# A change to a kernel

A Trainium2 kernel in raw Bass. Each change is traced through the code before it is run; then its result is given, and at the end why.

## The inputs

The reference program's inputs, by name, type and shape:

~~~text
x: float32 [1, 2048, 256]
ctx_2048: float32 [1, 1601, 512]
mask_S_fk1: float32 [2048]
mask_S_fk0: float32 [2048]
L0_xattn_Wq: float32 [256, 1024]
L0_xattn_Wk: float32 [512, 1024]
L0_xattn_Wv: float32 [512, 1024]
L0_xattn_Wo: float32 [1024, 256]
L0_xattn_bo: float32 [256]
L0_xattn_token_indices_A: int32 [2]
L0_xattn_token_indices_B: int32 [2]
L1_xattn_wq: float32 [256, 256]
L1_xattn_wk: float32 [512, 64]
L1_xattn_wv: float32 [512, 64]
L1_xattn_wo: float32 [256, 256]
L1_xattn_norm_w: float32 [256]
L2_xattn_Wq: float32 [256, 1024]
L2_xattn_Wk: float32 [512, 1024]
L2_xattn_Wv: float32 [512, 1024]
L2_xattn_Wo: float32 [1024, 256]
L2_xattn_bo: float32 [256]
L2_xattn_token_indices_A: int32 [2]
L2_xattn_token_indices_B: int32 [2]
L3_xattn_Wq: float32 [256, 1024]
L3_xattn_Wk: float32 [512, 1024]
L3_xattn_Wv: float32 [512, 1024]
L3_xattn_Wo: float32 [1024, 256]
L3_xattn_bo: float32 [256]
L3_xattn_token_indices_A: int32 [2]
L3_xattn_token_indices_B: int32 [2]
~~~

## The kernel

This version passes the check below. Parts that the changes do not touch are left out, as marked.

~~~python
from contextlib import ExitStack
import numpy as np
import concourse.bass as bass
from concourse import mybir
from concourse.alu_op_type import AluOpType as ALU
F32 = mybir.dt.float32
F32R = mybir.dt.float32r
I32 = mybir.dt.int32
ACT = mybir.ActivationFunctionType
AX = mybir.AxisListType
P128 = 128
BIG, HEADS, D = 3, 16, 64
GROUPS, D1 = 4, 16
ROUNDS = HEADS // GROUPS
NQ, NK, C, CC = 2048, 1601, 256, 512
PAIRS = HEADS // 2
QT, KT = NQ // P128, -(-NK // P128)
KREST = NK - (KT - 1) * P128
KP = NK + 1
KCH = [(0, 402), (402, 400), (802, 400), (1202, 400)]
JQ = NQ // 512
CT, CCT = C // P128, CC // P128
SUNITS = QT * len(KCH)
# ... lines 24 to 27 left out
QD = 32
# ... lines 29 to 39 left out
def rows_of(t):
    return KREST if t == KT - 1 else P128
# ... lines 42 to 82 left out
def ring_order():
    out = []
    for l in range(BIG):
        first = l * HEADS
        for q in range(QITEMS):
            out += [("s", first, i) for i in q_tiles(q)]
            if q == ROW_ITEM:
                out.append(("m", first, 0))
        for h in range(HEADS):
            for g in range(STEPS):
                for u in range(len(units(h, g))):
                    if takes_row(h, g, u):
                        out.append(("m", first + h + 1, 0))
                    if o_item(h, g, u) is not None:
                        out.append(("o", l * PAIRS + (h - 3) // 2, o_item(h, g, u)))
                    ahead, tiles = s_tiles(h, g, u)
                    out += [("s", first + h + ahead, i) for i in tiles]
                if takes_sums(h, g):
                    out.append(("z", first + h - 1, 0))
# ... lines 102 to 105 left out
RING_AT = {k: i for i, k in enumerate(RING)}
# ... lines 107 to 110 left out
def before_order():
    out = [("x", i, 0) for i in range(QT // 2)] + [("c", t, 0) for t in range(KT)]
    out += [("k", m, c) for m in range(2) for c in range(4)] + [("g", i, 0) for i in range(4)]
    for qd in range(QUADS):
        out += [("v", qd, t) for t in range(KT)]
        out += [("k", 2 + 4 * qd + i, c) for i in range(4) for c in range(4)]
    return out
def group_order():
    out = [("q", 0, j) for j in range(JQ)] + [("s", 0, i) for i in range(SUNITS)] + [("m", 0, 0)]
    for h in range(HEADS):
        for g in range(STEPS):
            for u in range(len(units(h, g))):
                if takes_row(h, g, u):
                    out.append(("m", h + 1, 0))
                if group_o_item(h, g, u) is not None:
                    out.append(("o", h // GROUPS - 1, group_o_item(h, g, u)))
                if group_q_item(h, g, u) is not None:
                    out.append(("q", h // GROUPS + 1, group_q_item(h, g, u)))
                ahead, tiles = s_tiles(h, g, u)
                out += [("s", h + ahead, i) for i in tiles]
            if takes_sums(h, g):
                out.append(("z", h - 1, 0))
    return out + [("z", HEADS - 1, 0)] + [("o", ROUNDS - 1, i) for i in range(8)]
GRING = group_order()
GRING_AT = {k: i for i, k in enumerate(GRING)}
# ... lines 136 to 139 left out
BEFORE = before_order()
BEFORE_AT = {k: i for i, k in enumerate(BEFORE)}
def attention_layers(nc, a):
    with ExitStack() as ctx:
        base = 16512
        def at(name, shape, offset, dt=F32):
            return nc.alloc_sbuf_tensor_at(name, shape, dt, offset=offset)
        def sem(name):
            return ctx.enter_context(nc.semaphore(name))
# ... lines 149 to 154 left out
        mpart = [at(f"mpart{b}", [128, QT, len(KCH)], o + 1536 + 256 * b) for b in range(2)]
# ... lines 156 to 182 left out
        P = at("P", [128, NP, JQ, 512], o)
# ... lines 184 to 186 left out
        PG = [at(f"PG{i}", [128, 512], o + 2048 * i) for i in range(NP * JQ)]
# ... lines 188 to 190 left out
        acc = [at(f"acc{b}", [128, JQ, 512], o + 8192 * b) for b in range(2)]
        wqh = at("wqh", [128, PAIRS, CT, 128], o, F32R)
        wql = at("wql", [128, PAIRS, CT, 128], o + 8192, F32R)
        xq = at("xq", [128, CT, NQ], o)
        o += 16384
        staging = [o + 4096 * i for i in range(5)] + staging
        stq = [at(f"stq{i}", [128, 2, 512], b, F32R) for i, b in enumerate(staging)]
        stw = [at(f"stw{i}", [128, 512], b) for i, b in enumerate(staging)]
        On = at("On", [128, NQ], o)
        o += 8192
        Oraw = at("Oraw", [128, 2, 512], o)
        Zs = at("Zs", [128, 512], o + 4096)
        R4 = at("R4", [128, 512], o + 6144)
        Z2 = at("Z2", [128, 2, 512], o + 4096)
        R = at("R", [128, 2, 512], o + 8192)
        o += 12288
        wo = [at(f"wo{b}", [128, C], o + 1024 * b) for b in range(2)]
        o += 2048
        o = main
        ch = at("ch", [128, CCT, KP], o, F32R)
        o += 25632
        cl = at("cl", [128, CCT, KP], o, F32R)
        o += 25632
        skh = [at(f"skh{b}", [128, KP], o + 12864 * b, F32R) for b in range(2)]
        skl = [at(f"skl{b}", [128, KP], o + 12864 * b + 6432, F32R) for b in range(2)]
        o += 2 * 12864
        wq_raw = [at(f"wq_raw{b}", [128, CT, 128], o + 1024 * b) for b in range(2)]
        wqs_h = [at(f"wqs_h{b}", [128, CT, 128], o + 2048 + 1024 * b, F32R) for b in range(2)]
        wqs_l = [at(f"wqs_l{b}", [128, CT, 128], o + 4096 + 1024 * b, F32R) for b in range(2)]
        o += 6144
        x_land = [at(f"x_land{i}", [128, QT // 2, C], o + 8192 * i) for i in range(2)]
        vt = at("vt", [128, KP], o)
        o += 16384
        c_land = at("c_land", [128, KT, CC], o)
        key, hit, hit2 = (at(n, [NROWS, KP], o + 6432 * i) for i, n in enumerate(("key", "hit", "hit2")))
        ext = at("ext", [NROWS, KP], o + 3 * 6432, F32R)
        o += 26624
        wv_raw = [at(f"wv_raw{b}", [128, CCT, 128], o + 2048 * b) for b in range(2)]
        wvh = at("wvh", [128, CCT, 4, 128], o + 4096, F32R)
        wvl = at("wvl", [128, CCT, 4, 128], o + 4096 + 8192, F32R)
        o += 4096 + 16384
        sv = at("sv", [128, 4, KT, 128], o)
        msk = at("msk", [2, NQ], o)
        bias_h = at("bias_h", [2, NQ], o + 8192, F32R)
        bias_l = at("bias_l", [2, NQ], o + 16384, F32R)
        o += 26624
        wk_raw = [at(f"wk_raw{b}", [128, CCT, 128], o + 2048 * b) for b in range(2)]
        wkh = [at(f"wkh{b}", [128, CCT, 128], o + 4096 + 2048 * b, F32R) for b in range(2)]
        wkl = [at(f"wkl{b}", [128, CCT, 128], o + 8192 + 2048 * b, F32R) for b in range(2)]
        o += 12288
        KG = [KS[1], KX[0], KS[0], KX[1]]
        GQ = [QX[0], QX[1], QS[2]]
        Q4hi, Q4lo = QS[0], QS[1]
        dK = dram("k_parts", (BIG * PAIRS, 2, 2, D, KP))
        dKG = dram("gk_parts", (2, 128, KP))
        dV = dram("v_tiles", (BIG * PAIRS, 128, KT, 128))
        dWq = dram("wq_parts", (BIG, 2, 128, PAIRS, CT, 128))
        dQ = dram("q_parts", (BIG * PAIRS, 2, 128, NQ))
        dExt = dram("key_rows", (BIG, NROWS, KP))
        dBias = dram("bias_rows", (2, 2, NQ))
        def bank(name):
            return ctx.enter_context(nc.psum_tensor(name, [128, 512], F32))
        ST = [bank(f"ST{i}") for i in range(3)]
        SS = [bank(f"SS{i}") for i in range(3)]
        OA, OB = bank("OA"), bank("OB")
        OAB = [OA, OB]
        PB = ST + SS + [OA, OB]
        GS = SS + [OB]
        GB = [ST[0], ST[1], OA, OB]
        d_xin, d_cin, d_msk, d_tok, d_key = sem("d_xin"), sem("d_cin"), sem("d_msk"), sem("d_tok"), sem("d_key")
        d_small = sem("d_small")
        d_wk = [sem(f"d_wk{b}") for b in range(2)]
        d_wv = [sem(f"d_wv{b}") for b in range(2)]
        d_wqr = [sem(f"d_wqr{b}") for b in range(2)]
        d_wqo = [sem(f"d_wqo{b}") for b in range(2)]
        d_k = [sem(f"d_k{b}") for b in range(2)]
        d_sv, d_bias, d_ext = sem("d_sv"), sem("d_bias"), sem("d_ext")
        pool_set, pool_sv, pool_vg = sem("pool_set"), sem("pool_sv"), sem("pool_vg")
        pe_set, act_set, dve_cl = sem("pe_set"), sem("act_set"), sem("dve_cl")
        act_wk, dve_wk = sem("act_wk"), sem("dve_wk")
        act_wv, dve_wv = sem("act_wv"), sem("dve_wv")
        act_wq, dve_wq = sem("act_wq"), sem("dve_wq")
        pe_k, act_k, dve_k = sem("pe_k"), sem("act_k"), sem("dve_k")
        pe_g, act_g = sem("pe_g"), sem("act_g")
        pe_v, act_v = sem("pe_v"), sem("act_v")
        dve_bias, dve_tok, dve_ext = sem("dve_bias"), sem("dve_tok"), sem("dve_ext")
        d_wq, d_wo, d_m = sem("d_wq"), [sem(f"d_wo{b}") for b in range(2)], sem("d_m")
        d_s = [sem(f"d_s{b}") for b in range(3)]
        d_x = [sem(f"d_x{b}") for b in range(2)]
        d_v = [sem(f"d_v{b}") for b in range(2)]
        d_q = [sem(f"d_q{i}") for i in range(NSTG)]
        act_xh, dve_xl = sem("act_xh"), sem("dve_xl")
        pe_q, act_qh, act_qw, pool_ql = sem("pe_q"), sem("act_qh"), sem("act_qw"), sem("pool_ql")
        pe_s, pe_m, pe_o, pe_z = sem("pe_s"), sem("pe_m"), sem("pe_o"), sem("pe_z")
        dve_ss, act_z = sem("dve_ss"), sem("act_z")
        dve_m = sem("dve_m")
        pe_st, act_p, pe_pv = sem("pe_st"), sem("act_p"), sem("pe_pv")
        dve_a, pool_a = sem("dve_a"), sem("pool_a")
        act_o, dve_r, d_r, pool_on = sem("act_o"), sem("dve_r"), sem("d_r"), sem("pool_on")
        pe_out, dve_out, d_out = sem("pe_out"), sem("dve_out"), sem("d_out")
        gd_k, gd_wq, gd_wo = sem("gd_k"), sem("gd_wq"), sem("gd_wo")
        act_sq, pe_sq, dve_var = sem("act_sq"), sem("pe_sq"), sem("dve_var")
        dve_inv, act_rms, g_xq = sem("dve_inv"), sem("act_rms"), sem("g_xq")
        pool_ones, dve_sel = sem("pool_ones"), sem("dve_sel")
        gpe_q, gact_q, gpe_o = sem("gpe_q"), sem("gact_q"), sem("gpe_o")
        gd_q, gd_m = [sem(f"gd_q{b}") for b in range(3)], sem("gd_m")
        gpe_s, gdve_ss = sem("gpe_s"), sem("gdve_ss")
        gdve_m, gpe_m = sem("gdve_m"), sem("gpe_m")
        gpe_st, gact_p, gpe_pv = sem("gpe_st"), sem("gact_p"), sem("gpe_pv")
        gact_o, gpe_z = sem("gact_o"), sem("gpe_z")
        gact_z, gdve_r = sem("gact_z"), sem("gdve_r")
        gpool_on = sem("gpool_on")
        def wait(eng, s, value):
            if value > 0:
                eng.wait_ge(s, value)
        def wait_bank(eng, at):
            if at < len(PB):
                return
            kind, n, c = BEFORE[at - len(PB)]
            if kind == "x":
                eng.wait_ge(act_set, n + 1)
            elif kind == "c":
                eng.wait_ge(dve_cl, n + 1 if n < KT - 1 else KT + 1)
            elif kind == "g":
                eng.wait_ge(act_g, n + 1)
            elif kind == "v":
                eng.wait_ge(act_v, n * KT + c + 1)
            elif n == 1:
                eng.wait_ge(act_k, 4 * n + c + 1)
            else:
                eng.wait_ge(dve_k, 4 * (n if n == 0 else n - 1) + c + 1)
        def wait_ring(eng, at):
            if at < len(SS):
                return
            kind, n, i = RING[at - len(SS)]
            if kind == "z":
                eng.wait_ge(act_z, z_banks(n) + i + 1)
            else:
                eng.wait_ge(dve_ss, DVE_AT[kind, n, i])
        def wait_group_ring(eng, at):
            if at < len(GS):
                return
            kind, n, i = GRING[at - len(GS)]
            if kind == "z":
                eng.wait_ge(gact_z, n + 1)
            else:
                eng.wait_ge(gdve_ss, GDVE_AT[kind, n, i])
        def wait_group_q(eng, rnd):
            for h in range(GROUPS * rnd, GROUPS * rnd + GROUPS):
                eng.wait_ge(gd_q[h % 3], 64 * (h // 3 + 1))
        def wait_added(eng, H, t):
            if t == 0:
                t = 1
            wait(eng, dve_a, added_by(dve_tiles, H, t))
            wait(eng, pool_a, added_by(pool_tiles, H, t))
        def added_by(tiles, H, t):
            mine = tiles(H % HEADS)
            return adds_before(tiles, H) + 2 * (mine.index(t) + 1) if t in mine else 0
        def k_stored(m):
            return 32 + 64 * (m // 2) if m % 2 == 0 else 64 * (m // 2)
        def slot(H, t):
            return (KT * (H % HEADS) + t) % NP
        def s_loaded(H):
            return sum(16 * (7 if i % HEADS == 0 else 4) for i in range(H % 3, H + 1, 3))
        def r_spread(H):
            return 128 * (H + 1 - (H + 1) // HEADS)
# ... lines 357 to 360 left out
        def _(sp):
# ... lines 362 to 368 left out
            sp.dma_start(c_land[0:KREST, KT - 1, :], a["ctx"][1536:NK, :]).then_inc(d_cin, 16)
# ... lines 370 to 423 left out
            for qd in range(QUADS):
                if qd < BIG:
                    sp.wait_ge(dve_ext, qd + 1)
                    sp.dma_start(dExt[qd, 0:4, :], words(ext[1:NROWS, :])).then_inc(d_ext, 16)
                    sp.dma_start(dExt[qd, 4:5, :], words(ext[0:1, :])).then_inc(d_ext, 16)
                sp.wait_ge(act_v, KT * (qd + 1))
                for w in range(4):
                    sp.dma_start(dV[4 * qd + w, :, :, :], sv[:, w, :, :]).then_inc(d_sv, 16)
                for i in range(4):
                    store_k(2 + 4 * qd + i)
                    next_wk(2 + 4 * qd + i)
                    u, n = 4 * qd + 4 + i, 4 * qd + i
# ... lines 436 to 481 left out
            def spread(H):
                sp.wait_ge(dve_r, z_banks(H) + 1)
                wait(sp, pool_on, 4 * H)
                for j in range(JQ):
                    for half in range(2):
                        r = 64 * (j % 2) + 32 * half
# ... lines 488 to 561 left out
            def stack(to, hi, lo, order, done):
                for i, r in enumerate(order):
                    rows = QD if i < 3 else D1
                    src = (hi, lo)[r]
                    sp.dma_start(words(to[i * QD:i * QD + rows, :]), src[0:rows, :]).then_inc(done, 16)
            def group_q(h):
# ... lines 568 to 570 left out
                q = slice(g * QD, g * QD + QD)
# ... lines 572 to 576 left out
            def group_layer():
# ... lines 578 to 581 left out
                for g in range(GROUPS):
                    k = slice(g * QD, g * QD + QD)
# ... lines 584 to 631 left out
        def _(gp):
# ... lines 633 to 640 left out
            gp.memset(sv[64:128, :, KT - 1, :], 0.0).then_inc(pool_sv, 1)
            gp.wait_ge(pool_sv, 1)
            gp.wait_ge(act_g, 4)
            gp.memset(Vg[:, :, :].rearrange("p t (g d) -> p (t g) d", g=GROUPS)[:, :, D1:QD], 1.0).then_inc(pool_vg, 1)
            def divide(H, j):
                c, r, e = j // 2, slice(64 * (j % 2), 64 * (j % 2) + 64), H % 2
                if H % HEADS == HEADS - 1:
                    gp.wait_ge(dve_r, z_banks(H) + c + 1)
                else:
                    gp.wait_ge(d_r, r_spread(H))
                gp.wait_ge(act_o, 2 * H + c + 1)
                wait(gp, pe_o, 8 * (H // 2))
                wait(gp, pool_on, 4 * H + j)
                gp.tensor_tensor(On[64 * e:64 * e + 64, j * 512:(j + 1) * 512], Oraw[r, c, :], R[r, c, :], ALU.mult)\
                    .then_inc(pool_on, 1)
            def head(H):
                first = adds_before(pool_tiles, H)
                for t in range(3, KT):
                    k = rows_of(t)
                    if H % HEADS > 0 and t in (7, 8, 9, 10):
                        gp.wait_ge(pool_a, first + 2 * min(t - 3, len(pool_tiles(H % HEADS))))
                        divide(H - 1, t - 7)
                        gp.wait_ge(pool_on, 4 * H - 3 + t - 7)
                    if t not in pool_tiles(H % HEADS):
                        continue
                    for c in range(2):
                        q = slice(2 * c, 2 * c + 2)
                        out = acc[H % 2][0:k, q, :]
                        gp.wait_ge(act_p, HU * H + JQ * t + 2 * c + 2)
                        if t == 3:
                            gp.wait_ge(dve_a, added_by(dve_tiles, H, 2) - 1 + c)
                        else:
                            gp.wait_ge(pool_a, first + 2 * (t - 4) + c + 1)
                        gp.tensor_tensor(out, out, P[0:k, slot(H, t), q, :], ALU.add).then_inc(pool_a, 1)
            def group_divide(h):
                g = h % GROUPS
                gp.wait_ge(gdve_r, h + 1)
                if g == 0 and h > 0:
                    gp.wait_ge(gpe_o, 8 * (h // GROUPS))
                for j in range(JQ):
                    q = slice(j * QD, j * QD + QD)
                    gp.tensor_tensor(On[g * QD:g * QD + QD, j * 512:(j + 1) * 512], Oraw[q, h % 2, :], R[q, h % 2, :],
                                     ALU.mult).then_inc(gpool_on, 1)
            def group_layer():
                gp.wait_ge(pe_st, HU * HEADS)
                gp.wait_ge(pool_on, 4 * HEADS)
                for k in KG:
                    gp.memset(words(k[3 * QD:4 * QD, :]), 1.0).then_inc(pool_ones, 1)
                for h in range(HEADS):
                    group_divide(h)
            for l in range(BIG):
                for n in range(QITEMS * l, QITEMS * (l + 1)):
                    i = n % QITEMS % NSTG
                    gp.wait_ge(act_qw, n + 1)
                    gp.tensor_tensor(stq[i][:, 0, :], stw[i][:, :], stq[i][:, 1, :], ALU.subtract)\
                        .then_inc(pool_ql, 1)
                for h in range(HEADS):
                    head(l * HEADS + h)
                for j in range(JQ):
                    divide(l * HEADS + HEADS - 1, j)
                if l == 0:
                    group_layer()
        @block.tensor
        def _(pe):
            pe.wait_ge(pool_set, 4)
            pe.wait_ge(d_xin, 32)
            for i in range(QT // 2):
                at = BEFORE_AT["x", i, 0]
                wait_bank(pe, at)
                for k in range(4):
                    t, ct = 2 * i + k // 2, k % 2
                    last = pe.transpose(PB[at % 8][:, k * 128:(k + 1) * 128],
                                        x_land[t // 8][:, t % 8, ct * 128:(ct + 1) * 128], ident[:, :])
                last.then_inc(pe_set, 1)
            pe.wait_ge(d_cin, 64)
            for t in range(KT):
                at, k = BEFORE_AT["c", t, 0], rows_of(t)
                wait_bank(pe, at)
                for ct in range(CCT):
                    last = pe.transpose(PB[at % 8][:, ct * 128:ct * 128 + k],
# ... lines 721 to 737 stand in the diff
            for i in range(4):
                at = BEFORE_AT["g", i, 0]
                wait_bank(pe, at)
                for t in range(4 * i, min(4 * i + 4, KT)):
                    k, c = rows_of(t), (t - 4 * i) * 128
                    last = pe.transpose(PB[at % 8][0:k, c:c + 128], vt[:, t * 128:t * 128 + k], ident[:, :])
# ... lines 744 to 758 stand in the diff
                at = RING_AT["s", H, i]
                if i == 0:
                    pe.wait_ge(d_s[H % 3], s_loaded(H))
                wait_ring(pe, at)
                qt, (o, w) = i // len(KCH), KCH[i % len(KCH)]
                pe.matmul(SS[at % 3][:, 0:w], QS[H % 3][0:SROWS, qt * 128:(qt + 1) * 128], KS[H % 3][0:SROWS, o:o + w],
                          start=True, stop=True).then_inc(pe_s, 1)
            def transpose_max(H):
                at = RING_AT["m", H, 0]
                pe.wait_ge(dve_m, H + 1)
                wait_ring(pe, at)
                pe.transpose(SS[at % 3][0:QT, 0:128], negm[:, :], ident[:, :]).then_inc(pe_m, 1)
            def scores(H, t, j):
                n, k = HU * H + JQ * t + j, rows_of(t)
                if t == 0 and j == 0:
                    pe.wait_ge(d_x[H % 2], 48 * (H // 2 + 1))
                    pe.wait_ge(d_m, 16 * (H + 1))
                u = n % (HU * HEADS)
                if u < 3:
                    pe.wait_ge(act_qw, QITEMS * (H // HEADS) + max(i for i in range(QITEMS) if i % 3 == n % 3) + 1)
                wait(pe, act_p, n - 2)
                bank, q = ST[n % 3][0:k, :], slice(j * 512, (j + 1) * 512)
                pe.matmul(bank, KX[H % 2][:, t * 128:t * 128 + k], QX[H % 2][:, q], start=True, stop=False)
                pe.matmul(bank, KS[H % 3][0:MXROW + 1, t * 128:t * 128 + k], QS[H % 3][0:MXROW + 1, q],
                          start=False, stop=True).then_inc(pe_st, 1)
            def values(H, t):
                k, e, n = rows_of(t), H % 2, H // 2
                if t == 0:
                    pe.wait_ge(d_v[n % 2], 16 * (n // 2 + 1))
                    wait(pe, act_o, 2 * H)
                for j in range(JQ):
                    r = 64 * (j % 2)
                    last = pe.matmul(OAB[j // 2][r:r + 64, :], Vp[n % 2][0:k, t, 64 * e:64 * e + 64],
                                     P[0:k, slot(H, t), j, :], start=t == 0, stop=t == KT - 1)
                last.then_inc(pe_pv, 1)
            def sums(H):
                at = RING_AT["z", H, 0]
                wait_added(pe, H, KT - 1)
                wait_ring(pe, at)
                for j in range(JQ):
                    last = pe.matmul(SS[at % 3][32 * j:32 * j + 32, :], ones[:, 0:32], acc[H % 2][:, j, :],
                                     start=True, stop=True)
                last.then_inc(pe_z, 1)
            def last_sums(H):
                own = range(KT - 2, KT)
                wait_added(pe, H, own[0] - 1)
                for c in range(2):
                    at = RING_AT["z", H, c]
                    wait_ring(pe, at)
                    for e in range(2):
                        bank, j = SS[at % 3][64 * e:64 * e + 64, :], 2 * c + e
                        pe.matmul(bank, ones[:, 0:64], acc[H % 2][:, j, :], start=True, stop=False)
                        for t in own:
                            k = rows_of(t)
                            last = pe.matmul(bank, ones[0:k, 0:64], P[0:k, slot(H, t), j, :],
                                             start=False, stop=t == KT - 1)
                    last.then_inc(pe_z, 1)
            def output(n, i):
                at, ct, j = RING_AT["o", n, i], i % CT, i // CT
                if i == 0:
                    pe.wait_ge(d_wo[n % 2], 16 * (n // 2 + 1))
                if ct == 0:
                    pe.wait_ge(pool_on, 4 * (2 * n + 1) + j + 1)
                wait_ring(pe, at)
                pe.matmul(SS[at % 3][:, :], wo[n % 2][:, ct * 128:(ct + 1) * 128], On[:, j * 512:(j + 1) * 512],
                          start=True, stop=True).then_inc(pe_o, 1)
            def q_phase(l):
                H0 = l * HEADS
                wait(pe, act_p, HU * H0)
                pe.wait_ge(d_wq, 32 * (l + 1))
                for q in range(QITEMS):
                    n, p, j = QITEMS * l + q, q // JQ, slice(q % JQ * 512, q % JQ * 512 + 512)
                    if p == 0:
                        pe.wait_ge(dve_xl, JQ * l + q + 1)
                    if q >= 3:
                        pe.wait_ge(act_qw, n - 2)
                    if l == 0 and q < 4:
                        for b in (q,) if q < 3 else range(3, 8):
                            wait_bank(pe, 8 + max(i for i in range(len(BEFORE)) if i % 8 == b))
                    bank = ST[q % 3][:, :]
                    for ct in range(CT):
                        pe.matmul(bank, wqh[:, p, ct, :], xh[:, ct, j], start=ct == 0, stop=False)
                        pe.matmul(bank, wqh[:, p, ct, :], xl[:, ct, j], start=False, stop=False)
                        last = pe.matmul(bank, wql[:, p, ct, :], xh[:, ct, j], start=False, stop=ct == CT - 1)
                        if ct == CT - 1:
                            last.then_inc(pe_q, 1)
                        tiles = q_tiles(q)
                        for i in tiles[len(tiles) * ct // CT:len(tiles) * (ct + 1) // CT]:
# ... lines 847 to 852 left out
            def head(l, h):
                H = l * HEADS + h
                for g in range(STEPS):
                    for u, (on, t, j) in enumerate(units(h, g)):
# ... lines 857 to 874 left out
            def group_project(rnd, j):
# ... lines 876 to 880 left out
                for ct in range(CT):
                    last = pe.matmul(GS[at % 4][:, :], gwq[:, ct, :], xq[:, ct, j * 512:(j + 1) * 512],
                                     start=ct == 0, stop=ct == CT - 1)
                last.then_inc(gpe_q, 1)
            def group_s(h, i):
# ... lines 886 to 889 left out
                qt, (o, w) = i // len(KCH), KCH[i % len(KCH)]
# ... lines 891 to 897 left out
            def group_scores(h, t, j):
                n, k = HU * h + JQ * t + j, rows_of(t)
# ... lines 900 to 904 left out
            def group_values(h, t):
                k, g = rows_of(t), h % GROUPS
                if t == 0:
                    wait(pe, gact_o, h)
                for j in range(JQ):
                    last = pe.matmul(OA[j * QD:j * QD + QD, :], Vg[0:k, t, g * QD:g * QD + QD],
                                     PG[slot(h, t) * JQ + j][0:k, :], start=t == 0, stop=t == KT - 1)
                last.then_inc(gpe_pv, 1)
# ... lines 913 to 917 left out
            def group_output(rnd, i):
                at, ct, j = GRING_AT["o", rnd, i], i % CT, i // CT
                if i == 0:
                    pe.wait_ge(gd_wo, 16 * (rnd + 1))
                if ct == 0:
                    pe.wait_ge(gpool_on, 4 * GROUPS * rnd + 4 * (GROUPS - 1) + j + 1)
                wait_group_ring(pe, at)
                pe.matmul(GS[at % 4][:, :], gwo[:, ct * 128:(ct + 1) * 128], On[:, j * 512:(j + 1) * 512],
                          start=True, stop=True).then_inc(gpe_o, 1)
            def group_head(h):
                for g in range(STEPS):
                    for u, (on, t, j) in enumerate(units(h, g)):
# ... lines 930 to 944 left out
            def group_layer():
                pe.wait_ge(act_p, HU * HEADS)
                pe.wait_ge(act_o, 2 * HEADS)
                for j in range(JQ):
                    pe.wait_ge(act_sq, j + 1)
                    for ct in range(CT):
                        last = pe.matmul(GB[j][:, :], ones[:, :], PG[2 * j + ct][:, :], start=ct == 0, stop=ct == CT - 1)
                    last.then_inc(pe_sq, 1)
# ... lines 953 to 978 left out
            for t in range(QT):
                if t >= 3:
                    pe.wait_ge(dve_out, t - 2)
                for ct in range(CT):
                    last = pe.transpose(ST[t % 3][:, ct * 128:(ct + 1) * 128], xacc[:, ct, t * 128:(t + 1) * 128],
                                        ident[:, :])
                last.then_inc(pe_out, 1)
        @block.scalar
        def _(act):
# ... lines 988 to 992 left out
            def split_x(l, j):
                if l == 0 and j == 0:
                    act.wait_ge(d_ext, 32 * BIG)
                q = slice(j * 512, j * 512 + 512)
                copy(xh[:, :, q], xacc[:, :, q]).then_inc(act_xh, 1)
            for i in range(QT // 2):
                act.wait_ge(pe_set, i + 1)
                copy(xacc[:, :, 2 * i * 128:(2 * i + 2) * 128].rearrange("p c (t q) -> p c t q", t=2),
                     PB[BEFORE_AT["x", i, 0] % 8][:, :].rearrange("p (t c q) -> p c t q", t=2, c=2)).then_inc(act_set, 1)
            for t in range(KT):
                bank, k = PB[BEFORE_AT["c", t, 0] % 8][:, :].rearrange("p (c k) -> p c k", c=CCT), rows_of(t)
                act.wait_ge(pe_set, QT // 2 + t + 1)
                copy(ch[:, :, t * 128:t * 128 + k], bank[:, :, 0:k]).then_inc(act_set, 1)
            copy(ch[:, :, NK:KP], bank[:, :, KREST - 1:KREST]).then_inc(act_set, 1)
            def split_wk(m):
                act.wait_ge(d_wk[m % 2], 16 * (m // 2 + 1))
                wait(act, pe_k, 4 * (m - 1))
                copy(wkh[m % 2][:, :, :], wk_raw[m % 2][:, :, :]).then_inc(act_wk, 1)
            def split_wv(u):
                act.wait_ge(d_wv[u % 2], 16 * (u // 2 + 1))
                wait(act, pe_v, KT * (u // 4))
                copy(wvh[:, :, u % 4, :], wv_raw[u % 2][:, :, :]).then_inc(act_wv, 1)
# ... lines 1015 to 1018 left out
            def take_k(m):
                for c, (o, w) in enumerate(KCH):
                    act.wait_ge(pe_k, 4 * m + c + 1)
                    bank = PB[BEFORE_AT["k", m, c] % 8]
                    if m == 1:
                        copy(vt[:, o:o + w], bank[:, 0:w]).then_inc(act_k, 1)
                    else:
                        if c == 0 and m >= 2:
                            wait(act, d_k[m % 2], k_stored(m - 2))
                        copy(skh[m % 2][:, o:o + w], bank[:, 0:w]).then_inc(act_k, 1)
# ... lines 1029 to 1036 left out
            for i in range(4):
                act.wait_ge(pe_g, i + 1)
                c = min(4, KT - 4 * i)
                k = rows_of(4 * i + c - 1)
                copy(Vg[0:k, 4 * i:4 * i + c, :], PB[BEFORE_AT["g", i, 0] % 8][0:k, 0:c * 128]
                     .rearrange("k (t d) -> k t d", t=c)).then_inc(act_g, 1)
            act.wait_ge(pool_sv, 1)
            for qd in range(QUADS):
                wait(act, d_sv, 64 * qd)
                for t in range(KT):
                    k = rows_of(t)
                    act.wait_ge(pe_v, KT * qd + t + 1)
                    copy(sv[0:k, :, t, :], PB[BEFORE_AT["v", qd, t] % 8][0:k, :].rearrange("k (w d) -> k w d", w=4))\
                        .then_inc(act_v, 1)
                for i in range(4):
                    m, u, n = 2 + 4 * qd + i, 4 * qd + 4 + i, 4 * qd + i
# ... lines 1053 to 1058 left out
                    if qd == QUADS - 1:
                        split_x(0, i)
            def exps(H, t):
# ... lines 1062 to 1069 left out
                for j in range(JQ):
                    n, k = HU * H + JQ * t + j, rows_of(t)
# ... lines 1072 to 1140 left out
            def group_exps(h, t, j):
                n, k, at = HU * h + JQ * t + j, rows_of(t), KT * h + t
# ... lines 1143 to 1146 left out
            def group_head(h):
                for g in range(STEPS):
                    if takes_sums(h, g - 1):
                        group_take_z(h - 1)
                    for u, (on, t, j) in enumerate(units(h, g)):
# ... lines 1152 to 1155 left out
            def group_layer():
                act.wait_ge(pe_pv, KT * HEADS)
                act.wait_ge(pe_z, z_banks(HEADS))
                for j in range(JQ):
                    act.wait_ge(dve_ss, DVE_AT["o", PAIRS - 1, 2 * j + 1])
                    for ct in range(CT):
                        last = act.activation(PG[2 * j + ct][:, :], xacc[:, ct, j * 512:(j + 1) * 512], ACT.Square)
                    last.then_inc(act_sq, 1)
                for j in range(JQ):
                    q = slice(j * 512, (j + 1) * 512)
# ... lines 1166 to 1182 left out
        def _(dve):
# ... lines 1184 to 1191 left out
            for t in range(KT):
                bank, k = PB[BEFORE_AT["c", t, 0] % 8][:, :].rearrange("p (c k) -> p c k", c=CCT), rows_of(t)
                dve.wait_ge(act_set, QT // 2 + t + 1 + (t == KT - 1))
                q = slice(t * 128, t * 128 + k)
                dve.tensor_tensor(cl[:, :, q], bank[:, :, 0:k], ch[:, :, q], ALU.subtract).then_inc(dve_cl, 1)
            dve.tensor_tensor(cl[:, :, NK:KP], bank[:, :, KREST - 1:KREST], ch[:, :, NK:KP], ALU.subtract)\
                .then_inc(dve_cl, 1)
            def split_wk(m):
                dve.wait_ge(act_wk, m + 1)
                dve.tensor_tensor(wkl[m % 2][:, :, :], wk_raw[m % 2][:, :, :], wkh[m % 2][:, :, :], ALU.subtract)\
                    .then_inc(dve_wk, 1)
            def split_wv(u):
                dve.wait_ge(act_wv, u + 1)
                dve.tensor_tensor(wvl[:, :, u % 4, :], wv_raw[u % 2][:, :, :], wvh[:, :, u % 4, :], ALU.subtract)\
# ... lines 1206 to 1210 left out
            def take_k(m):
                for c, (o, w) in enumerate(KCH):
                    dve.wait_ge(act_k, 4 * m + c + 1)
                    bank = PB[BEFORE_AT["k", m, c] % 8]
                    dve.tensor_tensor(skl[m % 2][:, o:o + w], bank[:, 0:w], skh[m % 2][:, o:o + w], ALU.subtract)\
                        .then_inc(dve_k, 1)
            def key_rows(l):
                if l == 0:
# ... lines 1219 to 1224 left out
                    dve.tensor_scalar(tok_add[:, :, :], tok[:, :, :], 0.0, float(NK), ALU.is_lt, ALU.mult).then_inc(dve_tok, 1)
# ... lines 1226 to 1253 left out
            def split_x(l, j):
                q = slice(j * 512, j * 512 + 512)
                dve.wait_ge(act_xh, JQ * l + j + 1)
                dve.tensor_tensor(xl[:, :, q], xacc[:, :, q], xh[:, :, q], ALU.subtract).then_inc(dve_xl, 1)
            for qd in range(QUADS):
                if qd < BIG:
                    key_rows(qd)
                for i in range(4):
                    m, u, n = 2 + 4 * qd + i, 4 * qd + 4 + i, 4 * qd + i
# ... lines 1263 to 1268 left out
                    if qd == QUADS - 1:
                        split_x(0, i)
            def s_max(H, i):
                dve.wait_ge(pe_s, SUNITS * H + i + 1)
                w, c = KCH[i % len(KCH)][1], i % len(KCH)
                dve.tensor_reduce(mpart[H % 2][:, i // len(KCH), c:c + 1], SS[RING_AT["s", H, i] % 3][:, 0:w],
# ... lines 1275 to 1283 left out
            def add(H, t):
                k = rows_of(t)
                for c in range(2):
                    q = slice(2 * c, 2 * c + 2)
# ... lines 1288 to 1306 left out
            def add_output(n, i):
                dve.wait_ge(pe_o, 8 * n + i + 1)
                x, bank = xacc[:, i % CT, i // CT * 512:i // CT * 512 + 512], SS[RING_AT["o", n, i] % 3]
                if n % PAIRS == 0:
                    dve.wait_ge(d_small, 16 * (BIG + 1))
                    dve.scalar_tensor_tensor(x, bank[:, :], bo[:, n // PAIRS, i % CT:i % CT + 1], x, ALU.add, ALU.add)\
                        .then_inc(dve_ss, 1)
                else:
                    dve.tensor_tensor(x, bank[:, :], x, ALU.add).then_inc(dve_ss, 1)
# ... lines 1316 to 1355 left out
            def group_lo(rnd, j):
                q = slice(j * 512, (j + 1) * 512)
                dve.wait_ge(gact_q, 4 * rnd + j + 1)
                dve.tensor_tensor(Q4lo[:, q], GS[GRING_AT["q", rnd, j] % 4][:, :], Q4hi[:, q], ALU.subtract).then_inc(gdve_ss, 1)
            def group_s_max(h, i):
                w, c = KCH[i % len(KCH)][1], i % len(KCH)
                dve.wait_ge(gpe_s, h * SUNITS + i + 1)
                dve.tensor_reduce(mpart[h % 2][:, i // len(KCH), c:c + 1], GS[GRING_AT["s", h, i] % 4][:, 0:w],
# ... lines 1364 to 1376 left out
            def group_add(rnd, i):
                ct, j = i % CT, i // CT
                dve.wait_ge(gpe_o, 8 * rnd + i + 1)
                x = xacc[:, ct, j * 512:(j + 1) * 512]
# ... lines 1381 to 1397 left out
            def group_layer():
# ... lines 1399 to 1402 left out
                def scaled(j):
                    q = slice(j * 512, (j + 1) * 512)
                    dve.wait_ge(act_rms, j + 1)
                    for ct in range(CT):
                        last = dve.scalar_tensor_tensor(xq[:, ct, q], xacc[:, ct, q], nw[:, ct:ct + 1], On[:, q],
                                                        ALU.mult, ALU.mult)
                    last.then_inc(g_xq, 1)
                for j in range(JQ):
                    q = slice(j * 512, (j + 1) * 512)
# ... lines 1412 to 1441 left out
def kernel(**inp):
# ... lines 1443 to 1452 left out
    for l, k in enumerate(big):
# ... lines 1454 to 1476 left out
    arrays = {
# ... lines 1478 to 1480 left out
        "wq": columns(wq, CT), "wk": columns(wk, CCT), "wv": columns(wv, CCT),
# ... lines 1482 to 1487 left out
        "key": np.tile(np.minimum(np.arange(KP), NK - 1).astype(f), (NROWS, 1)),
# ... lines 1489 to 1496 left out
~~~

## The check

Each version is built for the chip and then run in the instruction-level simulator with its race detector on. The run must end, and the outputs must be finite and agree with the reference within bounds. A version can fail by a data race, a semaphore race, a deadlock, NaN or inf, wrong values, a read of memory that it has not written, or a refusal by the build. The simulator fills memory that was never written with NaN and refuses most reads of bytes that still belong to an earlier tile.

## Change 1, to the kernel above

~~~diff
--- before.py
+++ after.py
@@ -721,17 +721,30 @@
                                         c_land[0:k, t, ct * 128:(ct + 1) * 128], ident[0:k, 0:k])
                 last.then_inc(pe_set, 1)
             pe.wait_ge(dve_cl, KT + 1)
+            def in_halves(banks, terms, done):
+                for i in range(len(terms[0])):
+                    for turn in range(2):
+                        for half in range(2):
+                            bank = half if turn == 0 else 1 - half
+                            r, (w, x) = slice(64 * half, 64 * half + 64), terms[bank][i]
+                            last = pe.matmul(banks[bank], w[r, :], x[r, :], start=i == 0 and turn == 0,
+                                             stop=i + 1 == len(terms[0]) and turn == 1)
+                            if i + 1 == len(terms[0]) and turn == 1:
+                                last.then_inc(done, 1)
             def project_k(m):
+                b = m % 2
                 pe.wait_ge(dve_wk, m + 1)
-                for c, (o, w) in enumerate(KCH):
-                    at, b, k = BEFORE_AT["k", m, c], m % 2, slice(o, o + w)
-                    wait_bank(pe, at)
-                    bank = PB[at % 8][:, 0:w]
-                    for ct in range(CCT):
-                        pe.matmul(bank, wkh[b][:, ct, :], ch[:, ct, k], start=ct == 0, stop=False)
-                        pe.matmul(bank, wkh[b][:, ct, :], cl[:, ct, k], start=False, stop=False)
-                        last = pe.matmul(bank, wkl[b][:, ct, :], ch[:, ct, k], start=False, stop=ct == CCT - 1)
-                    last.then_inc(pe_k, 1)
+                for c in range(0, len(KCH), 2):
+                    banks, terms = [], []
+                    for o, w in KCH[c:c + 2]:
+                        k = slice(o, o + w)
+                        at = BEFORE_AT["k", m, c + len(banks)]
+                        wait_bank(pe, at)
+                        banks.append(PB[at % 8][:, 0:w])
+                        terms.append([(x, y) for ct in range(CCT) for x, y in (
+                            (wkh[b][:, ct, :], ch[:, ct, k]), (wkh[b][:, ct, :], cl[:, ct, k]),
+                            (wkl[b][:, ct, :], ch[:, ct, k]))])
+                    in_halves(banks, terms, pe_k)
             for m in range(2):
                 project_k(m)
             pe.wait_ge(act_k, 8)
@@ -744,15 +757,24 @@
                 last.then_inc(pe_g, 1)
             for qd in range(QUADS):
                 pe.wait_ge(dve_wv, 4 * qd + 4)
-                for t in range(KT):
-                    at, k = BEFORE_AT["v", qd, t], slice(t * 128, t * 128 + rows_of(t))
-                    wait_bank(pe, at)
-                    bank = PB[at % 8][0:rows_of(t), :]
-                    for ct in range(CCT):
-                        pe.matmul(bank, ch[:, ct, k], wvh[:, ct, :, :], start=ct == 0, stop=False)
-                        pe.matmul(bank, ch[:, ct, k], wvl[:, ct, :, :], start=False, stop=False)
-                        last = pe.matmul(bank, cl[:, ct, k], wvh[:, ct, :, :], start=False, stop=ct == CCT - 1)
-                    last.then_inc(pe_v, 1)
+                for t0 in range(0, KT - 1, 2):
+                    banks, terms = [], []
+                    for t in (t0, t0 + 1):
+                        at, k = BEFORE_AT["v", qd, t], slice(t * 128, t * 128 + rows_of(t))
+                        wait_bank(pe, at)
+                        banks.append(PB[at % 8][0:rows_of(t), :])
+                        terms.append([(x, y) for ct in range(CCT) for x, y in (
+                            (ch[:, ct, k], wvh[:, ct, :, :]), (ch[:, ct, k], wvl[:, ct, :, :]),
+                            (cl[:, ct, k], wvh[:, ct, :, :]))])
+                    in_halves(banks, terms, pe_v)
+                at, k = BEFORE_AT["v", qd, KT - 1], slice((KT - 1) * 128, NK)
+                wait_bank(pe, at)
+                bank = PB[at % 8][0:KREST, :]
+                for ct in range(CCT):
+                    pe.matmul(bank, ch[:, ct, k], wvh[:, ct, :, :], start=ct == 0, stop=False)
+                    pe.matmul(bank, ch[:, ct, k], wvl[:, ct, :, :], start=False, stop=False)
+                    last = pe.matmul(bank, cl[:, ct, k], wvh[:, ct, :, :], start=False, stop=ct == CCT - 1)
+                last.then_inc(pe_v, 1)
                 for i in range(4):
                     project_k(2 + 4 * qd + i)
             def s_tile(H, i):
~~~

### Trace

1. The diff, hunk by hunk.
 - Hunk 1a adds `in_halves(banks, terms, done)`, which issues 64-row matmuls into two PSUM banks and increments `done` on the final matmul of each bank.
 - Hunk 1b rewrites `project_k(m)`. It takes chunks of `KCH` in pairs, uses banks `PB[at % 8]`, operands `wkh`, `wkl`, `ch`, `cl`, and semaphore `pe_k`.
 - Hunk 2 rewrites the value projection. Tiles t are taken in pairs 0..11 through `in_halves(..., pe_v)`. Tile 12 keeps the old form.
 - No buffer, semaphore name or consumer changes.

2. Operand shapes. `r = slice(64 * half, 64 * half + 64)` takes partitions 0..63 and 64..127.
 - For K, `w` is `wkh[b][r, ct, :]`, 64 x 128, and `x` is `ch[r, ct, k]`, 64 x 402 or 64 x 400.
 - For V, `w` is `ch[r, ct, k]`, 64 x 128, and `x` is `wvh[r, ct, :, :]`, 64 x 4 x 128, so 512 columns.
 - Both operands of one matmul start at the same partition, 0 or 64, which the Trainium skill's TensorE page names as row tile positions. Output is at most 512 fp32, one bank, starting at partition 0. Nothing here is out of bounds.

3. Are all products still summed? `terms` has CCT * 3 = 12 pairs per bank. For each i, turn 0 gives (half 0, bank 0), (half 1, bank 1). Turn 1 gives (half 0, bank 1), (half 1, bank 0). Each bank receives both halves of each term, 24 matmuls. The sum over 128 rows is complete.

4. Start flags. At i = 0, turn 0, bank 0 has its first matmul (half 0) with `start=True`, and bank 1 has its first (half 1) with `start=True`. All later ones have start False. The two groups are open together, but in separate banks, so neither clears the other's written bits. `stop` falls on i = 11, turn 1, the last of each bank. These flags hold.

5. Bank waits. `BEFORE` holds 8 "x", 13 "c", then "k" from index 21. For m = 0, c = 0: at = 21, bank 5; c = 1: at = 22, bank 6. `wait_bank(22)` concerns BEFORE[14], which is ("c", 6, 0), finished long before. In general at + 1 - 8 lies seven places before the pair's first item, so its matmuls were issued already. Can the earlier second wait form a cycle? No: it never asks for a consumer of the current pair. For the V pair (10, 11), the same distance applies, and tile 12 follows with `wait_bank` as before. The loop `range(0, 12, 2)` covers tiles 0..11, each with `rows_of` = 128. Tile 12 uses `slice(1536, 1601)`, 65 rows, equal to `KREST`.

6. Weight waits. `pe.wait_ge(dve_wk, m + 1)` is kept, and `dve_wv` at 4 * qd + 4 is kept. `split_wk` on the scalar engine waits `pe_k` at 4 * (m - 1) before overwriting `wkh[m % 2]`. That is a whole number of pairs, so both banks of the last pair are done at that count. `split_wv` waits `KT * (u // 4)`, 13 per quad, again the full total: 6 pairs give 12, plus 1 for tile 12. Totals are unchanged: 4 per m, 13 per quad.

7. Order of the increments inside a pair. At i = 11, turn 1:
 - half 0: `bank = 1 - half` = 1; this matmul ends bank 1 and does the first `then_inc(done, 1)`.
 - half 1: bank = 0; this matmul ends bank 0 and does the second increment.
 So for m = 0, c = 0 and 1, `pe_k` reaches 1 when chunk 1 (PB[6]) is complete, and 2 when chunk 0 (PB[5]) is complete.

8. Does the consumer allow for that swap? In the scalar `take_k`: `act.wait_ge(pe_k, 4 * m + c + 1)`, then `bank = PB[BEFORE_AT["k", m, c] % 8]`. For m = 0, c = 0 it waits for 1 and then copies `skh[0][:, 0:402]` from PB[5][:, 0:402]. The value 1 comes from the matmul that ended PB[6]. The final matmul of PB[5], half 1 of the last term, comes later on the TensorE queue and increments to 2. No wait covers it before the read. The Trainium skill's PSUM page says matmuls start and complete in program order, which orders the earlier writes but does not bring this later one before value 1. The read is unordered with a write of the same bank.

9. Could another wait on the scalar queue save it? Before this copy it has `act.wait_ge(pe_k, 1)` and, for m >= 2, `d_k` for stored buffers. Neither requires `pe_k` >= 2 for this pair. The vector `take_k` waits `act_k` at 4m + c + 1, raised by that same copy, and reads PB[5] with no further cover. For c = 1 the wait is 2, which covers both banks. A middle trip, m = 5, c = 2: count 23 ends chunk 3, while the wait for chunk 2 is 23, the same gap. The last m is alike.

10. The value side: `act.wait_ge(pe_v, KT * qd + t + 1)` with t = 0, qd = 0 waits for 1 and reads PB of ("v", 0, 0). Value 1 is raised by the end of tile 1's bank. The same fault repeats for even t from 0 to 10. Tile 12 waits for 13 and is ordered.

11. Row tiles in one bank. The sequence runs (half 1, bank 1) then (half 0, bank 1), and (half 1, bank 0) then (half 0, bank 0) of the next i. These are different row tiles back to back on one bank with no semaphore. The Trainium skill's PSUM page says different row tiles cannot access one bank at the same time, and software must keep them apart. Whether the simulator reports that is not settled by the code, but the kind of fault would also be a bank conflict.

12. Weighing. Sums, flags, shapes, bank reuse and totals close. The swapped final increments do not: the first scalar copy after the first pair reads PB[5] while TensorE's last matmul into it is unordered, on every schedule. The skipped last partial product could also give wrong values, but the race detector meets the unordered access at that point first. The forecast is a data race on a PSUM bank.

Verdict before the run: it fails with a data race (chance of passing: 3 in 100).

### Result

The version failed with a data race.

~~~text
PsumBankConflict: PSUM bank conflict (core 0): PE WRITE(OA) and the earlier PE WRITE(OA) both use PSUM bank 6, partitions 0-31, and nothing orders them: the earlier instruction is PE instruction #86 and engine PE is only synchronized with PE instructions through #84. PSUM collision: two Tensor Engine matmuls from different row tiles (stationary operands at SBUF partitions 64 and 0, tiling mode 64x128) write the same PSUM bank quadrant (partitions 0-127 and 0-127) without ordering. The PE array runs different row tiles of one tiling mode concurrently; on trn2 this is NRT error 1004 (PSUM_COLLISION) at 4 or more fp32 columns per matmul and silently wrong sums at 1-2 columns.
Prior Instruction I-6788 :  PE Matmult out=[dt.float32@OA_set:[[512, 128], [1, 400]]] in=[dt.float32r@ch_147_set+410514:[[6408, 64], [1, 400]], dt.float32r@wkh0_177_set+32768:[[512, 64], [1, 128]]] start_tensor_calc=True stop_tensor_calc=False tile_size=(64, 128) tile_position=(64, 0) 
Current Instruction I-6789 :  PE Matmult out=[dt.float32@OA_set:[[512, 128], [1, 400]]] in=[dt.float32r@ch_147_set+402:[[6408, 64], [1, 400]], dt.float32r@wkh0_177_set:[[512, 64], [1, 128]]] start_tensor_calc=False stop_tensor_calc=False tile_size=(64, 128) tile_position=(0, 0) 
  F
~~~

## Trying a fix

Step 11 found it: I-6788 (half 1) and I-6789 (half 0) both write OA, `PB[6]`; PE is synchronized only through #84, the 84 transposes. A repair needs a semaphore wait at each swap of halves, in `in_halves` for both projections. Step 8's reversed increments need mending too.

~~~diff
--- before.py
+++ after.py
@@ -272,4 +272,5 @@
         act_wq, dve_wq = sem("act_wq"), sem("dve_wq")
         pe_k, act_k, dve_k = sem("pe_k"), sem("act_k"), sem("dve_k")
+        pe_turn = sem("pe_turn")
         pe_g, act_g = sem("pe_g"), sem("act_g")
         pe_v, act_v = sem("pe_v"), sem("act_v")
@@ -722,14 +723,18 @@
                 last.then_inc(pe_set, 1)
             pe.wait_ge(dve_cl, KT + 1)
+            swaps = []
             def in_halves(banks, terms, done):
-                for i in range(len(terms[0])):
-                    for turn in range(2):
+                for turn in range(2):
+                    if turn == 1:
+                        swaps.append(turn)
+                        pe.wait_ge(pe_turn, 2 * len(swaps))
+                    for i in range(len(terms[0])):
                         for half in range(2):
-                            bank = half if turn == 0 else 1 - half
+                            bank = half if turn == 1 else 1 - half
                             r, (w, x) = slice(64 * half, 64 * half + 64), terms[bank][i]
                             last = pe.matmul(banks[bank], w[r, :], x[r, :], start=i == 0 and turn == 0,
                                              stop=i + 1 == len(terms[0]) and turn == 1)
-                            if i + 1 == len(terms[0]) and turn == 1:
-                                last.then_inc(done, 1)
+                            if i + 1 == len(terms[0]):
+                                last.then_inc(done if turn == 1 else pe_turn, 1)
             def project_k(m):
                 b = m % 2
~~~

Within a turn each bank has one row tile; the one swap per pair waits for both halves' last matmuls. In turn 1 half 0 ends bank 0 first, so `pe_k` and `pe_v` count in consumer order. Each bank still gets 24 matmuls and one `start`. Risks are one more semaphore, the changed summation order, and whether increments from concurrent row tiles count as ordered; queue order should settle the last. Chance of passing: 86 in 100.

The patched version passed the check.

The run confirms that the patched version builds and shows no bank conflict; it was not run on a chip. The patch cures the fault: with the turn loop outermost each bank changes its row tile once, and `pe.wait_ge(pe_turn, 2 * len(swaps))` orders that change for both projections. The try's "needs" is too strong: a separate bank for each row tile, with the partial sums added afterwards, would also keep the row tiles apart. It keeps the paired halves but gives up overlap across the swap. No run tested the reordered `done` increments alone, so that part is not proven necessary by a run.

## Why change 1 failed

The rule comes from the PSUM page of the Trainium skill and the message: matmuls from different row tiles must not use one bank at the same time, and software must order them. Before the change both projections contracted over all 128 rows, so they had no row tiles. A chip would be harmed: the PSUM page measured error 1004 at 4 or more columns, and here there are 400.

The trace in hindsight. The forecast was right, but it was led by another cause. Steps 7 to 10 rest the verdict on the swapped final increments; the reported pair is the one of step 11, which names the sequence and the rule correctly but leaves the report undecided. The result settles that doubt.

Step 12 is false in "the race detector meets the unordered access at that point first": the stop came at i = 0, turn 1, before any `pe_k` increment.

Step 9's "Neither requires" partly rests on left-out lines for what precedes `take_k`. For the value side of step 10 the deciding lines are printed, so the swap is a second fault by the code there, though no run showed it; the patched version lacks it, since its turn 1 ends bank 0 before bank 1.

To carry over. When matmuls run on row tiles, list which row tile writes each PSUM bank and quadrant, matmul by matmul. Wherever the row tile changes in one bank and quadrant between matmuls of one tiling mode, the earlier matmul's completion must be ordered before the later matmul, directly by a wait or an explicit drain, or through a chain of waits.
